# A change to a kernel

A Trainium2 kernel in raw Bass. Each change is traced through the code before it is run; then its result is given, and at the end why.

## The inputs

From the reference program:

~~~python
kernel_name = 'mk_gnn_preln_d4_gnn_r16_098c9e'
~~~

The reference program's inputs, by name, type and shape:

~~~text
x: float32 [3125, 256]
src: int32 [103125]
dst: int32 [103125]
edge_weight: float32 [103125]
L0_gnn_W1: float32 [256, 256]
L0_gnn_W2: float32 [256, 256]
L0_gnn_b: float32 [256]
L1_gnn_W: float32 [256, 256]
L1_gnn_b: float32 [256]
L1_gnn_W1: float32 [256, 256]
L1_gnn_b1: float32 [256]
L1_gnn_W2: float32 [256, 256]
L1_gnn_b2: float32 [256]
L2_gnn_W0: float32 [256, 256]
L2_gnn_b0: float32 [256]
L2_gnn_W1: float32 [256, 256]
L2_gnn_b1: float32 [256]
L2_gnn_gamma: float32 [256]
L2_gnn_beta: float32 [256]
L3_gnn_W: float32 [256, 256]
L3_gnn_attn_l: float32 [4, 64]
L3_gnn_attn_r: float32 [4, 64]
~~~

## The kernel

This version passes the check below. Parts that the changes do not touch are left out, as marked.

~~~python
import concourse.bass as bass
from concourse import mybir
import math
from contextlib import ExitStack
F32 = mybir.dt.float32
I32 = mybir.dt.int32
BF16 = mybir.dt.bfloat16
F32R = mybir.dt.float32r
ALU = mybir.AluOpType
ACT = mybir.ActivationFunctionType
AX = mybir.AxisListType
P = 128
N = 3125
D = 256
NT = -(-N // P)
NP = NT * P
# ... lines 17 to 22 left out
G = 26
# ... lines 24 to 26 left out
NGS = -(-EC // GS)
# ... lines 28 to 37 left out
CELLS = NP * NP
# ... lines 39 to 42 left out
H = 4
HD = D // H
FW = HD + 1
def skewed(eng, n, main, late=None, begun=False):
# ... lines 47 to 60 left out
def overlapped(eng, step):
    assert NT % 2
    m = NT // 2
    step((0, 0, 0), None)
    with eng.Fori(0, m - 3) as i:
        step((2 * i + 1, 1, i), (2 * i, 0))
        step((2 * i + 2, 0, i + 1), (2 * i + 1, 1))
    step((NT - 6, 1, m - 3), (NT - 7, 0))
# ... lines 69 to 76 stand in the diff
    return TURNS.get(k, k) if isinstance(k, int) else k
class Chain:
    def __init__(self, eng, sem):
        self.eng, self.sem, self.n, self.rounds = eng, sem, 0, 0
# ... lines 81 to 83 left out
    def after(self):
        self.eng.wait_ge(self.sem, self.rounds + self.n)
# ... lines 86 to 92 left out
        self.n, self.rounds = start + n * per, 0
class Shared:
    pass
def build(nc, x_in, src, dst, ew, first, firstw, iota, spot, dstg, vecs, cols, w0, w1, w2, w3, out):
    ctx = ExitStack()
    sems = {}
    def sem(name):
        if name not in sems:
            sems[name] = ctx.enter_context(nc.semaphore(name))
        return sems[name]
    with ctx:
        def sb(name, shape, dt=F32, c=ctx):
            return c.enter_context(nc.sbuf_tensor(name, shape, dt))
        table = nc.dram_tensor("table", [CELLS + EP + P * P, 2], F32)
# ... lines 107 to 111 left out
        psum = ctx.enter_context(nc.psum_tensor("psum", [P, 8, 512], F32))
        xs = sb("xs", [P, NT, D])
        hx = sb("hx", [P, NT, D + 1])
        ident = sb("ident", [P, P])
# ... lines 116 to 135 left out
        shared.first, shared.firstw = first, firstw
        shared.vecs, shared.cols, shared.w0 = vecs, cols, w0
# ... lines 138 to 140 left out
        shared.psum, shared.xs = psum, xs
        shared.hx, shared.ident, shared.rso = hx, ident, rso
# ... lines 143 to 154 left out
        aside = 2 * 2 * 4 * P
# ... lines 156 to 160 left out
def phase_edges_and_l0(nc, sem, sb, a):
    psum, xs, hx, ident, rso, dinv = a.psum, a.xs, a.hx, a.ident, a.rso, a.dinv
# ... lines 163 to 167 left out
    with ctx:
        def buf(name, shape, dt=F32):
            return sb(name, shape, dt, ctx)
# ... lines 171 to 181 left out
        tk = buf("tk", [P, 2, NT, P, 2])
# ... lines 183 to 188 left out
        ct, cb = half(0), half(1)
        wt = region[:, 2, :].rearrange("p (j s) -> p j s", j=NT)
# ... lines 191 to 198 left out
        io2, hlo, lob, hib, first, firstw = pieces(
# ... lines 200 to 217 left out
        row, ones, tile_k = buf("row", [1, 3 * NGS]), buf("ones", [1, NT]), buf("tilek", [NT, 1])
# ... lines 219 to 223 left out
        hk = buf("hk", [P, D])
# ... lines 225 to 235 left out
        g1 = buf("g1", [P, D])
# ... lines 237 to 264 left out
        def _(eng):
            rows = lambda t: t.rearrange("(p c) -> p c", p=P)
# ... lines 267 to 307 left out
                    eng.wait_ge(sem("ag"), 13 * (NT - 3) + 14)
                else:
                    eng.wait_ge(sem("wt"), k + 1)
# ... lines 311 to 331 left out
        def _(eng):
            made = [0]
# ... lines 334 to 355 left out
                    eng.wait_ge(sem("cols"), chunks)
# ... lines 357 to 374 left out
        def _(eng):
# ... lines 376 to 470 left out
                eng.sem_inc(sem("cols"), 1)
# ... lines 472 to 474 left out
            def dedupe(c):
# ... lines 476 to 513 left out
                to = slice(S0 + c * P, S0 + c * P + P)
# ... lines 515 to 518 left out
                eng.sem_inc(sem("cols"), 1)
# ... lines 520 to 535 left out
            eng.sem_inc(sem("row"), 1)
# ... lines 537 to 548 left out
            eng.sem_inc(sem("row"), 1)
# ... lines 550 to 572 left out
            def onehot(g, s, r):
                cols = lambda t: t[:, bass.ds(G * g, G)].unsqueeze(1)
                if not (isinstance(g, int) and g == 0):
                    eng.wait_ge(sem("hfree"), g)
                eng.tensor_tensor(hlo[:, s, :, :], cols(lobp).to_broadcast([P, P, G]), io2, ALU.is_equal).then_inc(sem("hot"), 1)
# ... lines 578 to 615 left out
            do(eng.memset(acc[:, :, :], 0.0))
            do(eng.tensor_reduce(a.most[:, :], valT[:, :, 0], AX.X, ALU.max))
# ... lines 618 to 625 stand in the diff
                    if n < 12:
                        part, more = acc[:, n % 2, 512 * (n // 2):512 * (n // 2) + 512], pL[:, n % 3, :]
                    else:
                        part, more = acc[:, :, 3072:NP], pL[:, 0, 0:2 * P].rearrange("p (o s) -> p o s", o=2)
                    eng.wait_ge(sem("ag"), 13 * j + n + 2)
                    eng.tensor_tensor(part, part, more, ALU.add).then_inc(sem("af"), 1)
                def folded(j, g):
                    eng.wait_ge(sem("run_t"), by_pe(j, 1))
                    eng.tensor_copy(gT, pgT).then_inc(sem("run"), 1)
                    eng.wait_ge(sem("run_t"), by_pe(j, 2))
                    eng.tensor_copy(g[:, :], pg1).then_inc(sem("run"), 1)
                def itself(w):
                    eng.tensor_tensor(w, w, ident[:, :], ALU.add).then_inc(sem("diag"), 1)
                def own(of=None):
                    j, z = of or prev
                    ch2.n, ch2.rounds = 0, j
                    eng.wait_ge(sem("g1"), j + 1)
                    at = tile_at(j)
                    ch2.do(eng.tensor_tensor(row(xs, at), row(xs, at), bc[:, 1, :], ALU.add))
                    ch2.after()
                aside = last or own_at_once
                def fill(*chunks):
# ... lines 648 to 662 stand in the diff
                    do(eng.tensor_scalar(q[:, :], pq[:, 0:D], one(rso), None, ALU.mult))
                    do(eng.tensor_scalar(msk[:, :], pq[:, D:D + 1], 0.0, None, ALU.is_gt))
                    after()
                    eng.wait_ge(sem("hk"), k + 1)
                    do(eng.tensor_tensor(ab[:, 0, :], q[:, :], hk[:, :], ALU.add))
                    after()
                    eng.tensor_tensor(ab[:, 1, :], q[:, :], hk[:, :], ALU.mult).then_inc(sem("ab"), 1)
                if aside:
                    itself(tk[:, s, at, :, 1])
                def spread_scale(g):
                    j, z = prev
                    eng.wait_ge(sem("af"), 3 + 13 * j + 2 * g + 2)
                    for c in range(2):
# ... lines 676 to 682 stand in the diff
                if prev and not aside:
                    own()
                if cur:
# ... lines 686 to 688 left out
                    do(eng.scalar_tensor_tensor(out=e2[:, :], in0=e1[:, :], scalar=0.01, in1=e1[:, :], op0=ALU.mult, op1=ALU.max))
# ... lines 690 to 696 stand in the diff
                    do(eng.reciprocal(nrm[:, 3:4], nrm[:, 2:3]))
                    after()
                    do(eng.scalar_tensor_tensor(out=row(xs, at), in0=e2[:, :], scalar=nrm[:, 3:4], in1=row(xs, at),
# ... lines 700 to 702 left out
                    do(eng.bn_stats(st1[:, :], row(xs, at)))
                    after()
                    eng.sem_inc(sem("pass"), 1)
# ... lines 706 to 712 stand in the diff
                    do(eng.tensor_tensor(ln1[:, 2:3], ln1[:, 1:2], one(dinv), ALU.mult))
                    after()
                    do(eng.scalar_tensor_tensor(out=ln1[:, 3:4], in0=mv1[:, 0:1], scalar=-1.0, in1=ln1[:, 2:3],
# ... lines 716 to 728 stand in the diff
        @block.scalar
        def _(eng):
            kf = lambda t: t.rearrange("(p c) -> p c", p=P)
            eng.dma_start(first, a.first).then_inc(sem("ld"), 16)
# ... lines 733 to 743 left out
            def windows(c):
# ... lines 745 to 749 left out
                if c > 1:
                    eng.wait_ge(sem("cols"), c)
                eng.dma_start(kb[:, s, :], cut(keyflat, KF + e)).then_inc(sem(f"base{s}"), 16)
                eng.dma_start(ewb[:, s, :], cut(a.ew, e)).then_inc(sem(f"base{s}"), 16)
                with eng.Fori(0, blocks) as b:
                    eng.wait_ge(sem(f"free{s}"), (c // 2) * blocks + b + 1)
                    for to, t, off in ((win[:, s, 0, :], keyflat, SH * b + (KF + e + 1)),
                                       (win[:, s, 1, :], keyflat, (KF + e - SH) - SH * b),
                                       (ewin[:, s, :], a.ew, SH * b + (e + 1))):
                        eng.dma_start(to[:, 0:P + SH - 1], window(t, off)).then_inc(sem(f"win{s}"), 16)
# ... lines 760 to 762 left out
                    eng.activation(ewp[:, s, 0:P + SH - 1], ewin[:, s, 0:P + SH - 1], ACT.Copy).then_inc(sem(f"inp{s}"), 1)
            def following(to, t, off):
                base = t[bass.ds(off, P)]
                reach = bass.AP(tensor=base.tensor, offset=base.offset, ap=[[S0, P], [1, S0 + SH - 1]])
                eng.dma_start(to, reach).then_inc(sem("win_o"), 16)
# ... lines 768 to 775 left out
            eng.activation(io2, io[:, :].unsqueeze(2).to_broadcast([P, P, G]), ACT.Copy).then_inc(sem("io2"), 1)
            eng.wait_ge(sem("ldx"), 32)
            aside = [hk[:, :], q[:, :], ab[:, 0, :], ab[:, 1, :]]
            for t in range(NT):
                if t > 3:
                    eng.wait_ge(sem("sum"), t - 3)
                eng.activation(aside[t % 4], xs[:, t, :], ACT.Copy, accum_out=rstd[:, t:t + 1]).then_inc(sem("sum"), 1)
            eng.wait_ge(sem("sum"), NT)
            eng.activation(mv[:, :, 0], rstd[:, :], ACT.Copy, scale=-1.0 / D).then_inc(sem("sum"), 1)
            eng.wait_ge(sem("sum"), NT + 1)
            for t in range(NT):
                if t > 3:
                    eng.wait_ge(sem("sum"), NT + 1 + t - 3)
                eng.activation(aside[t % 4], xs[:, t, :], ACT.Square, bias=mv[:, t, 0:1], accum_out=mv[:, t, 1:2]).then_inc(sem("sum"), 1)
            eng.wait_ge(sem("stat"), 1)
            eng.activation(od3[:, 0, :], od2[:, 0, :], ACT.Sqrt).then_inc(sem("stat_r"), 1)
            eng.wait_ge(sem("sum"), 2 * NT + 1)
            eng.activation(shift[:, :], mv[:, :, 1], ACT.Sqrt, bias=eps[:, :], scale=1.0 / D).then_inc(sem("stat_r"), 1)
# ... lines 794 to 796 left out
            eng.sem_inc(sem("wt"), 2)
# ... lines 798 to 800 left out
            for t in range(NT):
                eng.activation(hx[:, t, 0:D], xs[:, t, :], ACT.Relu, bias=od3[:, 1, t:t + 1], scale=od3[:, 0, t:t + 1])\
# ... lines 803 to 806 left out
            def take(k, g):
                w = min(4, NT - 4 * g)
                eng.wait_ge(sem("tc"), 7 * k + g + 1)
                eng.activation(cs[:, 4 * g:4 * g + w, :].rearrange("p j d -> p (j d)"), pC[:, g % 3, 0:w * P], ACT.Copy)\
                   .then_inc(sem("tv"), 1)
            def normal(k, to):
                eng.wait_ge(sem("ss"), k + 1)
                eng.activation(nrm[:, 1:2], nrm[:, 0:1], ACT.Sqrt).then_inc(sem("root"), 1)
                eng.wait_ge(sem("var1"), k + 1)
                eng.activation(ln1[:, 0:1], mv1[:, 1:2], ACT.Sqrt, bias=eps[:, :]).then_inc(sem("sd1"), 1)
                eng.wait_ge(sem("ln1"), k + 1)
# ... lines 818 to 841 stand in the diff
                    eng.wait_ge(sem("ct_out"), 16 * k)
                eng.activation(ct, tk[:, s, :, :, 0], ACT.Copy).then_inc(sem("ct"), 1)
                eng.wait_ge(sem("ct"), k + 3)
                eng.sem_inc(sem("pass"), 1)
                eng.dma_start(counts_t[:, :, bass.ds(at, 1), :].rearrange("j p k s -> p (j k) s"), ct).then_inc(sem("ct_out"), 16)
                eng.wait_ge(sem("abt"), k + 1)
                eng.activation(abT[:, :, :].rearrange("p c n -> p (c n)"), pab, ACT.Copy).then_inc(sem("abfree"), 1)
                if not (isinstance(k, int) and k == 0):
                    eng.wait_ge(sem("cb_out"), 16 * k)
                eng.activation(cb, cs, ACT.Copy).then_inc(sem("cb"), 1)
# ... lines 852 to 859 stand in the diff
            for g in range(3):
                take(0, g)
            overlapped(eng, step)
# ... lines 863 to 867 left out
        def _(eng):
            mm = lambda o, l, r_, st, sp: eng.matmul(o, l, r_, start=st, stop=sp, skip_group_check=True)
# ... lines 870 to 875 left out
            def opening():
# ... lines 877 to 884 left out
                def weights(m, b):
                    eng.wait_ge(sem("we_o"), 8 * b + m + 3)
                    mm(pW[:, 0:some], ident[:, :], wF[:, m % 2, 0:some], False, False).then_inc(sem("wf_o"), 1)
                begun = zeros(True, False)
                begun[1].then_inc(sem("ef_o"), 2)
                begun[2].then_inc(sem("wf_o"), 2)
# ... lines 891 to 901 left out
            def dedupe(c):
# ... lines 903 to 915 left out
                first = zeros(True, False)
# ... lines 917 to 933 left out
            eng.wait_ge(sem("row"), 1)
            eng.matmul(psum[0:NT, 3, 0:3 * NGS], ones[:, :], row[:, :], start=True, stop=True).then_inc(sem("spread"), 1)
            mm(ph, identb[:, :], zbb[:, 0:4 * NT], True, False).then_inc(sem("hfree"), 1)
            eng.wait_ge(sem("row"), 2)
            eng.transpose(needp, needf[:, :], ident[0:NT, 0:NT]).then_inc(sem("spread"), 1)
# ... lines 939 to 944 left out
            mm(ph, identb[:, :], zbb[:, 0:4 * NT], False, True).then_inc(sem("deg"), 1)
# ... lines 946 to 960 left out
            def turn_g(j, g):
                eng.wait_ge(sem("g1"), j + 1)
                for c in range(2):
                    last = eng.transpose(pgT[:, c * P:(c + 1) * P], g[:, c * P:(c + 1) * P], ident[:, :])
                last.then_inc(sem("run_t"), 1)
            def fold(j):
                eng.wait_ge(sem("run"), by_dve(j, 1))
# ... lines 968 to 974 stand in the diff
                    for g in range(7):
                        eng.wait_ge(sem("tv"), 14 + 7 * k + g + 1)
                        for j in range(4 * g, min(NT, 4 * g + 4)):
                            if isinstance(k, int) and k == 0:
                                eng.wait_ge(sem("u"), j + 1)
                            mul = mm(pq, cs[:, j, :], hx[:, j, :], j == 0, j == NT - 1)
                        if g == 0:
# ... lines 982 to 995 stand in the diff
                            mul = mm(pL[:, n % 3, :], g[:, n % 2 * P:n % 2 * P + P], of[:, 4 * (n // 2):4 * (n // 2) + 4, :], True, True)
                        else:
                            for o in range(2):
                                mul = mm(pL[:, 0, o * P:o * P + P], g[:, o * P:o * P + P], of[:, NT - 1, :], True, True)
                        mul.then_inc(sem("ag"), 1)
# ... lines 1001 to 1010 left out
                if prev and not cur:
                    turn_g(prev[0], hk)
                    for g, bank in enumerate(a.SPREAD_BANK):
                        for i in range(4):
                            eng.transpose(psum[:, bank, i * P:(i + 1) * P], dinv[:, 4 * g + i:4 * g + i + 1].to_broadcast([P, P]), ident[:, :])
                    fold(prev[0])
# ... lines 1017 to 1028 stand in the diff
                if prev:
                    gathered(range(cuts[1], cuts[2]))
                dense()
# ... lines 1032 to 1041 stand in the diff
                        turn(k + 1, 1 - s, g)
            eng.sem_inc(sem("ag"), 1)
            eng.wait_ge(sem("cols"), QB)
# ... lines 1045 to 1047 left out
            overlapped(eng, step)
def phase_l12(nc, sem, sb, a, f):
    psum, xs, hx, ident = a.psum, a.xs, a.hx, a.ident
    flat2 = lambda t: t.rearrange("p a d -> p (a d)")
    with ExitStack() as ctx:
        def buf(name, shape, dt=F32):
            return sb(name, shape, dt, ctx)
        s_ = lambda n: sem("l2_" + n)
        JC, NB, LAG = 5, 3, 3
        NQ = -(-NT // 4)
        tiles = lambda g: range(4 * g, min(NT, 4 * g + 4))
        real = lambda g: min(N, (4 * g + 4) * P) - 4 * g * P
        first = lambda g: min(4 * g, 3 * g + 4)
# ... lines 1061 to 1066 stand in the diff
        m_ = lambda n: sem("m_" + n)
        acc, wz, wo, bz, dinv = a.acc, a.wz, a.wo, a.bz, a.dinv
# ... lines 1069 to 1076 left out
        pD = lambda n, i: psum[:, 1 + 2 * (n % 2) + i, :]
        hidden_of = lambda n, m: a.zT_first[:, n, m, :] if n < 2 else zT[:, n % 2, m, 0:wide(n)]
# ... lines 1079 to 1085 stand in the diff
        yT = hx[:, :, :].rearrange("p t d -> p (t d)")[:, 0:2 * NP].rearrange("p (o s) -> p o s", o=2)
        h3 = zT[:, :, :, :].rearrange("p a b n -> p (a b n)").rearrange("p (r d) -> p r d", d=D)
# ... lines 1088 to 1103 left out
        def _(eng):
            eng.dma_start(w[:, :, :], a.w2.rearrange("(c p) o -> p c o", p=P)).then_inc(s_("par"), 16)
            eng.dma_start(b1[:, :], a.vecs[3:4, :].to_broadcast([P, D])).then_inc(s_("par"), 16)
            eng.dma_start(col[:, :], a.cols).then_inc(s_("par"), 16)
            for n in range(NQ * JC):
                g, j0 = n // JC, JC * (n % JC)
                nt = len(batch(g))
                if n >= NB:
                    eng.wait_ge(s_("sum"), n - NB + 1)
                for t, d in ((ca, a.counts_b), (cb, a.counts_t)):
                    eng.dma_start(t[n % NB][:, 0:nt, :, :].rearrange("p k j d -> p k (j d)"),
                                  d.ap()[first(g):first(g) + nt, :, j0:j0 + JC, :].rearrange("k p j d -> p k (j d)"))\
                       .then_inc(s_(f"c{n % NB}"), 16)
# ... lines 1117 to 1208 left out
        def _(eng):
            mm = lambda o, l, r_, st, sp: eng.matmul(o, l, r_, start=st, stop=sp, skip_group_check=True)
# ... lines 1211 to 1227 left out
            def turn(n, i, two):
                if n or i:
                    eng.wait_ge(m_("hT"), 2 * n + i)
                for c in range(2):
                    for q, t in enumerate(two):
                        eng.wait_ge(m_("hx"), t + 1)
                        last = eng.transpose(pA[:, (c * len(two) + q) * P:(c * len(two) + q + 1) * P], hx[:, t, c * P:(c + 1) * P], ident[:, :])
                last.then_inc(m_("T"), 1)
            def neighbour(n, i, two):
# ... lines 1237 to 1239 left out
                for q, t in enumerate(two):
                    for c in range(2):
# ... lines 1242 to 1248 stand in the diff
                for i in range(2):
                    final(n, i)
            eng.wait_ge(s_("par"), 48)
            for n in range(NM):
# ... lines 1253 to 1264 left out
                for i, two in turns:
# ... lines 1266 to 1268 left out
                    if i == 0 and n >= NM - 2:
# ... lines 1270 to 1276 stand in the diff
                    for o in range(2):
                        own_product(g, o)
                if n == 0:
                    eng.wait_ge(m_("low"), (NT + 1) // 2)
# ... lines 1281 to 1287 stand in the diff
                    for j in range(JC):
# ... lines 1289 to 1291 left out
                else:
                    for o in range(2):
                        for j in range(JC):
# ... lines 1295 to 1340 left out
        def _(eng):
# ... lines 1342 to 1349 left out
            def add(n):
                nt = len(batch(n // JC))
# ... lines 1352 to 1359 stand in the diff
                factor = pS[:, 0:wide(n)] if n > 2 else psum[:, a.SPREAD_BANK[n], :]
# ... lines 1361 to 1378 left out
            def take(n):
                for i, two in pairs_of(n):
                    eng.wait_ge(m_("NB"), 2 * n + i + 1)
# ... lines 1382 to 1385 left out
            def lower(n):
                for i, two in pairs_of(n):
                    eng.wait_ge(m_("up"), 2 * n + i + 1)
                    eng.tensor_tensor(flat2(zr[:, 1, two.start:two.stop, :]), zz[:, i, 0:len(two) * D],
                                      flat2(zr[:, 0, two.start:two.stop, :]).bitcast(F32), ALU.subtract).then_inc(m_("low"), 1)
# ... lines 1391 to 1466 left out
            def normal(n):
                eng.wait_ge(s_("sd"), n + 1)
                line(normed[n], s_("ln"))
# ... lines 1470 to 1511 left out
def counts_again(nc, sem, sb, a):
    psum, ident = a.psum, a.ident
    NG_ = -(-NT // 4)
    s_ = lambda n: sem("ca_" + n)
    with ExitStack() as ctx:
        tk = sb("ca_tk", [P, 2, NT, P, 2], F32, ctx)
        cs = sb("ca_cs", [P, 2, NT, P], F32, ctx)
        rows = a.table.ap()[0:CELLS, :].rearrange("(k p c) w -> k p (c w)", k=NT, p=P)
# ... lines 1520 to 1558 left out
def l2_exact(nc, sem, sb, a, f):
    psum, xs, hx, ident = a.psum, a.xs, a.hx, a.ident
    flat2 = lambda t: t.rearrange("p a d -> p (a d)")
    with ExitStack() as ctx:
        def buf(name, shape, dt=F32):
            return sb(name, shape, dt, ctx)
        s_ = lambda n: sem("l2x_" + n)
        JC, NB, LAG = 5, 2, 3
# ... lines 1567 to 1569 left out
        rows = lambda t: min(P, N - t * P)
        ca = buf("l2xc", [P, NB, 4, JC, P])
        cb = buf("l2xp", [P, NB, 4, JC, P, 2])
# ... lines 1573 to 1590 left out
        def _(eng):
# ... lines 1592 to 1595 left out
            for n in range(NQ * JC):
                g, j0 = n // JC, JC * (n % JC)
                nt = len(tiles(g))
# ... lines 1599 to 1655 left out
        def _(eng):
            mm = lambda o, l, r_, st, sp: eng.matmul(o, l, r_, start=st, stop=sp, skip_group_check=True)
# ... lines 1658 to 1677 left out
            for n in range(NQ * JC):
                g, j0 = n // JC, JC * (n % JC)
                cols = real(g)
# ... lines 1681 to 1690 left out
                for j in range(JC):
                    nt = len(tiles(g))
# ... lines 1693 to 1732 left out
        def _(eng):
# ... lines 1734 to 1747 left out
            def add(n):
                nt = len(tiles(n // JC))
# ... lines 1750 to 1752 left out
                eng.tensor_tensor(here, here, there, ALU.add).then_inc(s_("sum"), 1)
# ... lines 1754 to 1821 left out
            def normal(g):
                eng.wait_ge(s_("sd"), g + 2)
                line(slice(4 * g, 4 * g + len(tiles(g))))
# ... lines 1825 to 1853 left out
RANGES = [(0, 12), (12, 13)]
BLOCK = 5
PASSES = [(h, r) for h in range(H) for r in range(len(RANGES))]
# ... lines 1857 to 1884 left out
        f.sc, f.sc02, f.rr = (a.small[:, scores * n:scores * n + scores].rearrange("p (t h) -> p t h", t=NT) for n in range(3))
# ... lines 1886 to 1901 left out
    def sem(name):
        if name not in sems:
            sems[name] = ctx.enter_context(nc.semaphore(name))
        return sems[name]
# ... lines 1906 to 1914 left out
    def sem(name):
        if name not in sems:
            sems[name] = left.pop()
        return sems[name]
    return sem
def l3_fast(nc, sem, sb, a, f, out):
    psum, xs, hx, ident = a.psum, a.xs, a.hx, a.ident
    ftx, sc, edges, rr = f.ftx, f.sc, f.edges, f.rr
    rrows = nc.dram_tensor("ratio_rows", [H, NP], F32)
    s_ = lambda n: sem("l3f_" + n)
    with ExitStack() as ctx:
        def buf(name, shape, dt=F32):
            return sb(name, shape, dt, ctx)
# ... lines 1928 to 1934 stand in the diff
        oT, dT = buf("oT", [P, 2, 4 * P]), buf("dT", [P, 4 * P])
        den, rden = buf("fden", [P, MOST]), buf("frden", [P, MOST])
        low = buf("flow", [P, MOST, HD])
# ... lines 1938 to 1944 stand in the diff
            end = 3 * c + 3 if c < 3 else RANGES[r][1]
            return 3 * c * P, min(end * P, N - RANGES[r][0] * P)
        size = lambda r, c: piece(r, c)[1] - piece(r, c)[0]
        longest = lambda r, cs: max(size(r, c) for c in cs)
        rows = lambda t: min(P, N - t * P)
        FIRST_HALVES = ((0, 6), (6, RANGES[0][1]))
        ROWS_AT, TURN_AT, DIVIDE_AT, POSITIVE_AT, FINISH_AT = 6, 3, 8, 13, 16
# ... lines 1952 to 1955 left out
        def _(eng):
            def load(m):
                t0, nt = RANGES[PASSES[m // NB][1]]
                j0 = m % NB * BLOCK
                if m > NC:
                    eng.wait_ge(s_("w"), BLOCK * (m - NC) + BLOCK + 1)
                eng.dma_start(cj[:, m % NC, 0:nt, :, :].rearrange("p k j d -> p k (j d)"),
                              a.counts_b.ap()[t0:t0 + nt, :, j0:j0 + BLOCK, :].rearrange("k p j d -> p k (j d)")).then_inc(s_(f"cj{m % NC}"), 16)
            def widen(p):
                h, r = PASSES[p]
                lo, n = RANGES[r][0] * P, RANGES[r][1] * P
                eng.dma_start(rb[:, p % 2, 0:n], rrows.ap()[h:h + 1, lo:lo + n].to_broadcast([P, n])).then_inc(s_(f"rb{p % 2}"), 16)
            def store(p):
                h, r = PASSES[p]
                t0, nt = RANGES[r]
                t1 = min(NT - 1, t0 + nt)
                eng.wait_ge(s_("x"), p + 1)
                eng.dma_start(out[t0 * P:t1 * P, column(h)].rearrange("(t p) d -> p t d", p=P), xs[:, t0:t1, column(h)]).then_inc(s_("out"), 16)
                if t1 < t0 + nt:
                    eng.dma_start(out[t1 * P:N, column(h)], xs[0:N - t1 * P, t1, column(h)]).then_inc(s_("out"), 16)
            for p in range(len(PASSES)):
                for b in range(NB):
# ... lines 1978 to 1985 stand in the diff
                if p:
                    store(p - 1)
            h, (t0, nt) = PASSES[-1][0], RANGES[PASSES[-1][1]]
# ... lines 1989 to 1993 left out
            eng.dma_start(out[(NT - 1) * P:N, column(h)], xs[0:N - (NT - 1) * P, NT - 1, column(h)]).then_inc(s_("out"), 16)
            eng.wait_ge(s_("out"), 16 * (len(PASSES) + H + 1))
        @block.gpsimd
        def _(eng):
            eng.wait_ge(s_("exp"), 2)
# ... lines 1999 to 2002 left out
        def _(eng):
            eng.wait_ge(s_("z"), 1)
            eng.activation(qs[:, :, :], rr[:, :, 0:H], ACT.Exp, scale=0.8).then_inc(s_("exp"), 1)
            eng.activation(e2[:, :, :], rr[:, :, 0:H], ACT.Exp, scale=0.2).then_inc(s_("exp"), 1)
            nt = RANGES[0][1]
# ... lines 2008 to 2018 stand in the diff
                eng.wait_ge(s_("m"), NT * (LAST + 1))
                eng.wait_ge(s_("turned"), LAST)
                for bank in range(2):
                    n = longest(r, (2 * bank, 2 * bank + 1))
                    eng.activation(oT[:, bank, 0:n], acc[LAST % 2][:, bank, 0:n], ACT.Copy).then_inc(s_("oT"), 1)
                eng.wait_ge(s_("x"), LAST)
                for b, (lo, hi) in enumerate(HALVES):
                    eng.wait_ge(s_("ev"), LAST + 1 + b)
                    eng.activation(low[:, lo:hi, :], o[:, t0 + lo:t0 + hi, column(h)], ACT.Relu, scale=-1.0).then_inc(s_("low"), 1)
                    eng.wait_ge(s_("low"), LAST + 1 + b)
                    eng.activation(low[:, lo:hi, :], low[:, lo:hi, :], ACT.Exp, scale=-1.0).then_inc(s_("elu"), 1)
            for p, (h, r) in enumerate(PASSES[:LAST]):
                t0, nt = RANGES[r]
# ... lines 2032 to 2034 left out
                for bank in range(2):
                    n = longest(r, (2 * bank, 2 * bank + 1))
                    eng.activation(oT[:, bank, 0:n], acc[p % 2][:, bank, 0:n], ACT.Copy).then_inc(s_("oT"), 1)
                n = longest(r, range(4))
                eng.activation(dT[:, 0:n], sums[p % 2][:, 0:n], ACT.Copy).then_inc(s_("oT"), 1)
# ... lines 2040 to 2051 left out
                eng.activation(low[:, 0:nt, :], o[:, span(r), column(h)], ACT.Relu, scale=-1.0).then_inc(s_("low"), 1)
                eng.wait_ge(s_("low"), p + 1)
                eng.activation(low[:, 0:nt, :], low[:, 0:nt, :], ACT.Exp, scale=-1.0).then_inc(s_("elu"), 1)
            last_pass()
        @block.vector
        def _(eng):
# ... lines 2058 to 2069 left out
            def divide(p):
                t0, nt = RANGES[PASSES[p][1]]
# ... lines 2072 to 2093 left out
            for p, (h, r) in enumerate(PASSES):
                nt = RANGES[r][1]
# ... lines 2096 to 2124 left out
            t0, nt = RANGES[r]
# ... lines 2126 to 2158 left out
            finish_half(0)
            positive_half(1)
# ... lines 2161 to 2174 stand in the diff
                    eng.wait_ge(s_("oT"), 3 * p + bank + 1)
                    n = longest(r, (2 * bank, 2 * bank + 1))
                    for lo in range(0, n, P):
                        eng.transpose(acc[p % 2][0:min(P, n - lo), bank, lo:lo + P], oT[:, bank, lo:min(n, lo + P)], ident[:, :])
# ... lines 2179 to 2199 left out
            for p, (h, r) in enumerate(PASSES):
                if p > 1:
# ... lines 2202 to 2209 stand in the diff
                        eng.wait_ge(s_("ft_first"), k + 1)
# ... lines 2211 to 2227 left out
def l3_tail(nc, sem, sb, a, out):
    xs, o = a.xs, a.hx[:, :, 0:D]
    s_ = lambda n: sem("l3t_" + n)
    with ExitStack() as ctx:
# ... lines 2232 to 2250 left out
        def _(eng):
            for c, t in enumerate(parts):
                eng.wait_ge(s_("neg"), c + 1)
                eng.activation(neg[:, t, :], neg[:, t, :], ACT.Exp).then_inc(s_("elu"), 1)
# ... lines 2255 to 2262 left out
def l3_general(nc, sem, sb, a, ftx, sc, sc02, rr):
    psum, hx, ident = a.psum, a.hx, a.ident
    rows = nc.dram_tensor("rows", [2 * H, NP], F32)
    rrows = nc.dram_tensor("rrows", [2 * H, NP], F32)
    s_ = lambda n: sem("l3g_" + n)
    flat2 = lambda t: t.rearrange("p a d -> p (a d)")
    with ExitStack() as ctx:
        def buf(name, shape, dt=F32):
            return sb(name, shape, dt, ctx)
# ... lines 2272 to 2278 left out
        rsb = buf("rsb", [2 * H, NP])
        pR = psum[:, 4:6, :]
# ... lines 2281 to 2340 left out
            eng.sem_inc(s_("rr"), 1)
# ... lines 2342 to 2347 left out
    with ExitStack() as ctx:
        def buf(name, shape, dt=F32):
            return sb(name, shape, dt, ctx)
# ... lines 2351 to 2376 left out
        def _(eng):
            def head(h, u, i):
                def step(cur, prev):
                    if cur:
                        k, s, half = cur
                        eng.wait_ge(s_(f"rb{u}"), 32 * i + 32)
                        eng.wait_ge(s_("mm"), NT * h + k + (4 if isinstance(k, int) else 1))
                        eng.activation(t4[:, s, :], rb[:, u, 0, :], ACT.Identity,
                                       bias=flat2(sc[:, bass.ds(k, 1), bass.ds(h, 1)])).then_inc(s_("t1"), 1)
                    if prev:
                        k, s, half = prev
                        eng.wait_ge(s_("mx"), NT * h + k + 1)
                        eng.activation(t4[:, s, :], t4[:, s, :], ACT.Exp).then_inc(s_("ex"), 1)
# ... lines 2390 to 2392 left out
        def _(eng):
            eng.sem_inc(s_("ev"), 2)
            eng.sem_inc(s_("pm"), 2)
            def head(h, u, i):
                def step(cur, prev):
                    if cur:
                        k, s, half = cur
                        eng.wait_ge(s_("t1"), NT * h + k + 1)
                        eng.scalar_tensor_tensor(out=t4[:, s, :], in0=rb[:, u, 1, :],
                                                 scalar=flat2(sc02[:, bass.ds(k, 1), bass.ds(h, 1)]),
                                                 in1=t4[:, s, :], op0=ALU.add, op1=ALU.max).then_inc(s_("mx"), 1)
                    if prev:
                        k, s, half = prev
                        eng.wait_ge(s_("ex"), NT * h + k + 1)
                        loads = (NT - NT // 2, NT // 2)[s % 2]
                        eng.wait_ge(s_(f"cj{s % 2}"), 16 * (loads * h + half + 1))
                        eng.scalar_tensor_tensor(out=t4[:, s, :], in0=t4[:, s, :], scalar=1.0,
                                                 in1=cj[:, s % 2, :, :].rearrange("p k d -> p (k d)"),
                                                 op0=ALU.min, op1=ALU.mult).then_inc(s_("pm"), 1)
# ... lines 2412 to 2429 left out
        def _(eng):
            eng.sem_inc(s_("mm"), 4)
            def head(h, u, i):
                def step(cur, prev):
                    if cur:
                        k, s, half = cur
                        if isinstance(k, int):
                            eng.wait_ge(s_("ev"), h + 1)
                        eng.wait_ge(s_("pm"), NT * h + k + 3)
                        for d in range(NT):
                            last = eng.matmul(at_(u, d), t4[:, s, d * P:(d + 1) * P],
                                              ftx[:, bass.ds(k, 1), bass.ds(h, 1), :].rearrange("p a h d -> p (a h d)"),
                                              start=isinstance(k, int) and d % PB == 0, stop=True, skip_group_check=True)
                        last.then_inc(s_("mm"), 1)
# ... lines 2444 to 2477 left out
~~~

## The check

Each version is built for the chip and then run in the instruction-level simulator with its race detector on. The run must end, and the outputs must be finite and agree with the reference within bounds. A version can fail by a data race, a semaphore race, a deadlock, NaN or inf, wrong values, a read of memory that it has not written, or a refusal by the build. The simulator fills memory that was never written with NaN and refuses most reads of bytes that still belong to an earlier tile.

## Change 1, to the kernel above

~~~diff
--- before.py
+++ after.py
@@ -69,8 +69,8 @@
     step((NT - 5, 0, m - 2), (NT - 6, 1))
     step((NT - 4, 1, m - 2), (NT - 5, 0))
     step((NT - 3, 0, m - 1), (NT - 4, 1), own_at_once=True)
-    step((NT - 2, 1, m - 1), None, own_at_once=True)
-    step((NT - 1, 0, m), (NT - 2, 1), last=True)
+    step((NT - 2, 1, m - 1), (NT - 3, 0), begun=True, own_at_once=True)
+    step((NT - 1, 0, m), (NT - 2, 1), begun=True, last=True)
     step(None, (NT - 1, 0))
 CAUGHT_UP = 7
 def tile_at(k):
@@ -618,8 +618,8 @@
             after()
             eng.sem_inc(sem("af"), 3)
             ch2 = Chain(eng, sem("dve2"))
-            begun = ch.n
-            def step(cur, prev, last=False, own_at_once=False):
+            made = ch.n
+            def step(cur, prev, begun=False, last=False, own_at_once=False):
                 row = lambda t, k: t[:, bass.ds(k, 1), :].rearrange("p a d -> p (a d)")
                 def lift(n, of=None):
                     j, z = of or prev
@@ -648,15 +648,15 @@
                     if prev and aside:
                         for n in chunks:
                             lift(n)
-                if prev and not last:
+                if prev and not begun:
                     folded(prev[0], g1 if cur else hk)
-                if prev and cur and not last:
+                if prev and cur and not begun:
                     eng.wait_ge(sem("wt"), prev[0] + 3)
                     itself(row(wt, tile_at(prev[0])))
                 if cur:
                     k, s, r = cur
                     at = tile_at(k)
-                    ch.n, ch.rounds = begun, 13 * k
+                    ch.n, ch.rounds = made, 13 * k
                     one = lambda t: t[:, bass.ds(at, 1)]
                     eng.wait_ge(sem("q"), k + 1)
                     eng.wait_ge(sem("abfree"), k + 1)
@@ -676,7 +676,7 @@
                         eng.tensor_tensor(acc[:, c, a.group(g)], acc[:, c, a.group(g)], psum[:, a.SPREAD_BANK[g], 0:4 * P], ALU.mult)\
                            .then_inc(sem("run"), 1)
                 if prev:
-                    for n in range(CAUGHT_UP, CAUGHT_UP + 2) if last else range(5 if aside else 13):
+                    for n in range(CAUGHT_UP, CAUGHT_UP + 2) if begun else range(5 if aside else 13):
                         lift(n)
                         if not cur and n in (1, 3):
                             spread_scale(n // 2)
@@ -690,7 +690,7 @@
                     after()
                     eng.tensor_tensor_reduce(out=sq[:, :], in0=e2[:, :], in1=e2[:, :], scale=1.0, scalar=0.0,
                                              op0=ALU.mult, op1=ALU.add, accum_out=nrm[:, 0:1]).then_inc(sem("ss"), 1)
-                    fill(*((9,) if last else (5, 6)))
+                    fill(*((9,) if begun else (5, 6)))
                     eng.wait_ge(sem("root"), k + 1)
                     do(eng.tensor_scalar(nrm[:, 2:3], nrm[:, 1:2], 1e-12, None, ALU.max))
                     after()
@@ -706,7 +706,7 @@
                     do(eng.bn_aggr(mv1[:, :], st1[:, :]))
                     after()
                     eng.sem_inc(sem("var1"), 1)
-                    fill(*((10,) if last else (7, 8)))
+                    fill(*((10,) if begun else (7, 8)))
                     eng.wait_ge(sem("sd1"), k + 1)
                     do(eng.reciprocal(ln1[:, 1:2], ln1[:, 0:1]))
                     after()
@@ -716,13 +716,13 @@
                                                 op0=ALU.mult, op1=ALU.mult))
                     after()
                     eng.sem_inc(sem("ln1"), 1)
-                    fill(*((11, 12) if last else (9, 10, 11, 12)))
-                    assert ch.n == begun + 13, ch.n - begun
-                if prev and own_at_once:
-                    own()
+                    fill(*((11, 12) if begun else (9, 10, 11, 12)))
+                    assert ch.n == made + 13, ch.n - made
                 if own_at_once:
-                    folded(k, g1 if s else hk)
-                    for n in range(CAUGHT_UP if s else 13):
+                    if not begun:
+                        own()
+                    folded(k, g1)
+                    for n in range(CAUGHT_UP):
                         lift(n, (k, s))
                     own((k, s))
             overlapped(eng, step)
@@ -818,24 +818,22 @@
                 eng.sem_inc(sem("pass"), 1)
                 eng.activation(to[:, :], xs[:, bass.ds(tile_at(k), 1), :].rearrange("p a d -> p (a d)"), ACT.Relu,
                                bias=ln1[:, 3:4], scale=ln1[:, 2:3]).then_inc(sem("g1"), 1)
-            def step(cur, prev, last=False, own_at_once=False):
+            def step(cur, prev, begun=False, last=False, own_at_once=False):
                 if not cur:
                     return
                 k, s, r = cur
                 at = tile_at(k)
                 one = lambda t: t[:, bass.ds(at, 1)]
-                if prev and not last:
+                if prev and not begun:
                     normal(prev[0], g1)
                 take(k, 3)
                 take(k, 4)
-                if prev and not last:
+                if prev and not begun:
                     eng.wait_ge(sem("ag"), 13 * prev[0] + 1)
                     eng.activation(wt, tk[:, prev[1], :, :, 1], ACT.Copy).then_inc(sem("wt"), 1)
                 take(k, 5)
                 take(k, 6)
                 eng.wait_ge(sem("ab"), k + 2)
-                if own_at_once and s:
-                    eng.wait_ge(sem("ag"), 13 * k + 1)
                 eng.activation(hk[:, :], xs[:, bass.ds(at, 1), :].rearrange("p a d -> p (a d)"), ACT.Relu,
                                bias=one(shift), scale=one(rstd)).then_inc(sem("hk"), 1)
                 if not (isinstance(k, int) and k == 0):
@@ -852,8 +850,10 @@
                 eng.wait_ge(sem("cb"), k + 1)
                 eng.sem_inc(sem("pass"), 1)
                 eng.dma_start(counts_b[bass.ds(at, 1), :, :, :].rearrange("a p j d -> (a p) j d"), cb).then_inc(sem("cb_out"), 16)
+                if own_at_once:
+                    eng.wait_ge(sem("ag"), 13 * k + 1)
                 if last or own_at_once:
-                    normal(k, g1 if s else hk)
+                    normal(k, hk if last else g1)
                 if not last:
                     for g in range(3):
                         take(k + 1, g)
@@ -968,7 +968,7 @@
                 for c in range(2):
                     last = mm(pg1, gT[:, c * P:(c + 1) * P], wz[:, c, :], c == 0, c == 1)
                 last.then_inc(sem("run_t"), 1)
-            def step(cur, prev, last=False, own_at_once=False):
+            def step(cur, prev, begun=False, last=False, own_at_once=False):
                 if cur:
                     k, s, r = cur
                     eng.wait_ge(sem("ab"), k + 1)
@@ -982,14 +982,14 @@
                             eng.wait_ge(sem(f"tk{s}1"), 16 * r + 16)
                         if g + 3 < 7:
                             turn(k, s, g + 3)
-                        if prev and not last and g == 2:
+                        if prev and not begun and g == 2:
                             turn_g(prev[0], g1)
-                        if prev and not last and g == 4:
+                        if prev and not begun and g == 4:
                             fold(prev[0])
                     mul.then_inc(sem("q"), 1)
                 def gathered(chunks, tile=None):
                     j, z = tile or prev
-                    of, g = (wt, g1) if cur and not (tile or last) else (tk[:, z, :, :, 1], g1 if z else hk)
+                    of, g = (wt if cur and not (tile or begun) else tk[:, z, :, :, 1]), (g1 if cur else hk)
                     for n in chunks:
                         eng.wait_ge(sem("af"), 13 * j + max(n + 1, 3))
                         if n < 12:
@@ -1017,12 +1017,12 @@
                 def ready(j):
                     eng.wait_ge(sem("run"), by_dve(j, 2))
                     eng.wait_ge(sem("diag"), j + 1)
-                if prev and not last:
+                if prev and not begun:
                     ready(prev[0])
                 if not cur:
                     gathered(range(13))
                     return
-                cuts = (CAUGHT_UP, CAUGHT_UP + 1, CAUGHT_UP + 2, 13) if last else (0, 3, 5, 13)
+                cuts = (CAUGHT_UP, CAUGHT_UP + 1, CAUGHT_UP + 2, 13) if begun else (0, 3, 5, 13)
                 if prev:
                     gathered(range(cuts[0], cuts[1]))
                 turn_ab()
@@ -1032,10 +1032,10 @@
                 if prev:
                     gathered(range(cuts[2], cuts[3]))
                 if own_at_once:
-                    turn_g(k, g1 if s else hk)
+                    turn_g(k, g1)
                     fold(k)
                     ready(k)
-                    gathered(range(CAUGHT_UP if s else 13), (k, s))
+                    gathered(range(CAUGHT_UP), (k, s))
                 if not last:
                     eng.wait_ge(sem(f"tk{1 - s}0"), 16 * (r + s) + 16)
                     for g in range(3):
@@ -1061,6 +1061,7 @@
         batch = lambda g: range(first(g), first(g + 1))
         filled = lambda g: slice(first(g) * P, min(N, first(g + 1) * P))
         assert first(NQ) == NT
+        width = lambda g: min(len(batch(g)) * P, -(-(N - first(g) * P) // 8) * 8)
         normed = [slice(0, 2), slice(2, 4)] + [slice(4 * g, min(NT, 4 * g + 4)) for g in range(1, NQ)]
         group_of = lambda t: t // 2 if t < 4 else t // 4 + 1
         rows = lambda t: min(P, N - t * P)
@@ -1079,7 +1080,7 @@
         more = buf("l2m", [P, NB, 2, 4, JC, P], BF16)
         ca = [more[:, n, 0, :, :, :] for n in range(NB)]
         cb = [more[:, n, 1, :, :, :] for n in range(NB)]
-        both = buf("l2both", [P, 2, 4, JC, P], F32R)
+        both = buf("l2both", [P, 2, JC, 4 * P], F32R)
         zr = buf("l2z", [P, 2, NT, D], F32R)
         zz = buf("l2zz", [P, 2, 2 * D])
         hT = acc
@@ -1242,7 +1243,7 @@
                         last = mm(pz[:, i, q * D:(q + 1) * D], hT[:, c, t * P:(t + 1) * P], w[:, 2 + c, :], c == 0, c == 1)
                 last.then_inc(m_("NB"), 1)
             def own_product(g, o):
-                cols = len(batch(g)) * P
+                cols = width(g)
                 for c in range(2):
                     mm(pY[g % 2][:, o, 0:cols], w[:, c, o * P:(o + 1) * P], hT[:, c, first(g) * P:first(g) * P + cols], c == 0, False)
             for n in range(2):
@@ -1270,7 +1271,7 @@
                         own_product(n - NM + 2, 1)
             for n in range(NQ * JC):
                 g, j0 = n // JC, JC * (n % JC)
-                cols = len(batch(g)) * P
+                cols = width(g)
                 out = pY[g % 2]
                 if n % JC == 0 and g > 1:
                     eng.wait_ge(s_("y"), 2 * (g - 1))
@@ -1281,7 +1282,7 @@
                 eng.wait_ge(s_("sum"), n + 1)
                 def block_row(j, o):
                     for i in range(2):
-                        last = mm(out[:, o, 0:cols], zr[:, i, j0 + j, o * P:(o + 1) * P], both[:, n % 2, 0:len(batch(g)), j, :],
+                        last = mm(out[:, o, 0:cols], zr[:, i, j0 + j, o * P:(o + 1) * P], both[:, n % 2, j, 0:cols],
                                   False, j0 + j == NT - 1 and i == 1)
                     return last
                 if n < NQ * JC - 1:
@@ -1352,8 +1353,8 @@
                 eng.wait_ge(s_(f"c{n % NB}"), 32 * (n // NB + 1))
                 if n > 1:
                     eng.wait_ge(s_("used"), n - 1)
-                all_of = lambda t: t[:, 0:nt, :, :].rearrange("p k j d -> p (k j d)")
-                eng.tensor_tensor(all_of(both[:, n % 2, :, :, :]), all_of(ca[n % NB]), all_of(cb[n % NB]), ALU.add).then_inc(s_("sum"), 1)
+                eng.tensor_tensor(both[:, n % 2, :, 0:nt * P].rearrange("p j (k d) -> p k j d", d=P),
+                                  ca[n % NB][:, 0:nt, :, :], cb[n % NB][:, 0:nt, :, :], ALU.add).then_inc(s_("sum"), 1)
             def scale(n):
                 if n > 2:
                     eng.wait_ge(m_("S"), n - 2)
@@ -1928,7 +1929,7 @@
         NW, NC, FIRST = 4, 2, 3
         MOST, QUARTER, NB = 13, P // 4, NT // BLOCK
         qs, e2, ng = buf("l3q", [P, NT, H]), buf("l3e2", [P, NT, H]), buf("l3ng", [P, H])
-        rsb = buf("ratio_sb", [H, NP])
+        rx, rsb = buf("ratio_x", [P, H, NT]), buf("ratio_sb", [H * NT, P])
         rb = buf("ratio", [P, 2, MOST * P])
         wgt = buf("wgt", [P, NW, MOST * P])
         cj = buf("fcj", [P, NC, MOST, BLOCK, P], BF16)
@@ -1938,7 +1939,7 @@
         o = hx[:, :, 0:D]
         acc = [psum[:, 3 * b:3 * b + 2, :] for b in range(2)]
         sums = [psum[:, 3 * b + 2, :] for b in range(2)]
-        pR = psum[:, 6:8, :]
+        pR = psum[:, 6, 0:P]
         column = lambda h: slice(HD * h, HD * h + HD)
         span = lambda r: slice(RANGES[r][0], RANGES[r][0] + RANGES[r][1])
         def piece(r, c):
@@ -1978,8 +1979,8 @@
                     if p or b:
                         load(NB * p + b)
                     if p == 0 and b == NB - 2:
-                        eng.wait_ge(s_("rows"), 7)
-                        eng.dma_start(rrows.ap(), rsb[:, :]).then_inc(s_("rr_out"), 16)
+                        eng.wait_ge(s_("rows"), 1)
+                        eng.dma_start(rrows.ap().rearrange("h (t p) -> (h t) p", p=P), rsb[:, :]).then_inc(s_("rr_out"), 16)
                         eng.wait_ge(s_("rr_out"), 16)
                     if p + 1 < len(PASSES) and b == NB - 2:
                         widen(p + 1)
@@ -2008,11 +2009,9 @@
             for lo, hi in FIRST_HALVES:
                 eng.activation(rb[:, 0, lo * P:hi * P], psum[:, 0:3, :].rearrange("p b n -> p (b n)")[:, lo * P:hi * P], ACT.Exp,
                                bias=ng[:, 0:1], scale=-0.8).then_inc(s_("rbp"), 1)
-            eng.activation(rr[:, :, H:2 * H], rr[:, :, H:2 * H], ACT.Exp, scale=-0.8).then_inc(s_("exp"), 1)
-            for g in range(7):
-                w = min(4, NT - 4 * g) * P
-                eng.wait_ge(s_("rowed"), g + 1)
-                eng.activation(rsb[:, 4 * g * P:4 * g * P + w], pR[0:H, g % 2, 0:w], ACT.Copy).then_inc(s_("rows"), 1)
+            eng.activation(rx[:, :, :].rearrange("p h t -> p t h"), rr[:, :, H:2 * H], ACT.Exp, scale=-0.8).then_inc(s_("exp"), 1)
+            eng.wait_ge(s_("rowed"), 1)
+            eng.activation(rsb[:, :], pR[0:H * NT, :], ACT.Copy).then_inc(s_("rows"), 1)
             def last_pass():
                 h, r = PASSES[LAST]
                 t0, nt = RANGES[r]
@@ -2161,14 +2160,9 @@
             finish_half(1)
         @block.tensor
         def _(eng):
-            def row(g):
-                if g == 0:
-                    eng.wait_ge(s_("exp"), 3)
-                if g > 1:
-                    eng.wait_ge(s_("rows"), g - 1)
-                for t in range(4 * g, min(NT, 4 * g + 4)):
-                    last = eng.transpose(pR[0:H, g % 2, (t - 4 * g) * P:(t - 4 * g + 1) * P], rr[:, t, H:2 * H], ident[:, :])
-                last.then_inc(s_("rowed"), 1)
+            def all_rows():
+                eng.wait_ge(s_("exp"), 3)
+                eng.transpose(pR[0:H * NT, :], rx[:, :, :].rearrange("p h t -> p (h t)"), ident[:, :]).then_inc(s_("rowed"), 1)
             def turn(p):
                 r = PASSES[p][1]
                 for bank in range(2):
@@ -2202,8 +2196,8 @@
                     eng.wait_ge(s_("ev"), p - 1)
                 for k in range(NT):
                     n = NT * p + k
-                    if p == 0 and ROWS_AT <= k < ROWS_AT + 7:
-                        row(k - ROWS_AT)
+                    if p == 0 and k == ROWS_AT:
+                        all_rows()
                     if p and k == TURN_AT:
                         turn(p - 1)
                     if p == 0 and k < FIRST:
~~~

### Trace

1. The diff, in order.
 - `overlapped`: the step for tile NT-2 gains prev (NT-3, 0) and `begun=True`, and the NT-1 step gains `begun=True`.
 - Vector `step`: `last` becomes `begun` in the lift ranges and fills. The own-tile part is `folded(k, g1)` plus seven lifts. Touches `af`, `ag`, `run`, `acc`, `pL`.
 - Scalar `step`: `wait_ge(ag, 13*k+1)` moves from before the `hk` write (odd slot only) to before `normal`, for every `own_at_once` step. The target is `g1`, or `hk` when last.
 - Tensor `step`: `gathered` picks its operands differently, and the own tile gets chunks 0..6.
 - `phase_l12`: `width(g)`, `both` reshaped to [P, 2, JC, 4P], the sum rewritten as a 4-D view.
 - `l3_fast`: `rx` [P, H, NT], `rsb` [100, 128], `pR` in bank 6, one transpose and one copy for `rows`/`rowed`, and the DRAM write rearranged.

2. Constants. NT = ceil(3125/128) = 25, m = 12. The tail steps are k=22 (prev 21, `own_at_once`, not begun), k=23 (prev 22, begun, `own_at_once`), k=24 (prev 23, begun, last), then the closing step for 24.

3. Counter `af`. The vector engine does `eng.sem_inc(sem("af"), 3)` once, and each `lift` ends in `.then_inc(sem("af"), 1)`. After lift n of tile j, af = 3 + 13j + n + 1. The tensor engine waits `13 * j + max(n + 1, 3)` before chunk n, so chunk n needs lift n-3 of the same tile once n is 3 or more. This agrees with the three `pL` slots.

4. Counter `ag`. The tensor engine does `eng.sem_inc(sem("ag"), 1)` once, then one increment per chunk. After chunk n of tile j, ag = 13j + n + 2, which agrees with the wait in `lift`. The wait `13*k + 1` therefore means that all 13 chunks of tile k-1 are complete. The left-in wait `13 * (NT - 3) + 14` has the same base.

5. Does the new scalar wait resolve for k=23? Prev is 22, j=22, 13j=286. Its chunks 0..6 and lifts 0..6 are done in step 22, so af = 296. The vector engine then lifts 7 and 8 (`range(CAUGHT_UP, CAUGHT_UP + 2)`), and after `ss` runs `fill(9)`, so af = 299. Chunk 12 needs 286+13 = 299. It is released before the vector engine reaches `wait_ge(root, 24)`. ag reaches 300 = 13*23+1, the scalar engine goes on to `normal(23, g1)`, and `root` follows. Taken alone this step closes, and `g1` is free of tile 22's readers when it is overwritten.

6. Does the same wait resolve for k=22, where prev is 21 and `begun` is false? 13j = 273.
 - Before the tile, 21 tiles are complete: ag = 274, af = 276.
 - Vector: `aside = last or own_at_once` is true, so `range(5 if aside else 13)` performs lifts 0..4. Then come e1 and e2, `ss`, and `fill(*((9,) if begun else (5, 6)))`, giving lifts 5 and 6. af = 276 + 7 = 283.
 - Vector next executes `eng.wait_ge(sem("root"), k + 1)`, that is root >= 23.
 - Lifts 7 and 8 come only in the fill after `var1`, and lifts 9..12 only after the `ln1` increment. All stand behind the `root` wait.

7. Who raises `root` to 23? Only `normal`, by the Sqrt `.then_inc(sem("root"), 1)`, once per tile. In scalar step 22 `normal(21, g1)` runs at the top because `prev and not begun` holds, bringing root to 22. The 23rd increment is `normal(22, g1)`, under `if last or own_at_once`. Directly in front of it now stands
`if own_at_once: eng.wait_ge(sem("ag"), 13 * k + 1)`, which is ag >= 287.

8. Can ag reach 287 first? The tensor engine uses cuts (0, 3, 5, 13).
 - Chunks 0..9 of tile 21 need at most af >= 273+10 = 283, which is met. ag becomes 274 + 10 = 284.
 - Chunk 10 needs af >= 284. af stands at 283 until lift 7.
 - Lift 7 is behind root >= 23 on the vector engine, root is behind ag >= 287 on the scalar engine, and ag is behind af >= 284 on the tensor engine.

 The cycle has three engines and no other printed increment of any of the three counters. Each wait sits in its own engine's instruction stream, so a later instruction cannot pass it.

9. Could an initial extra count in `root` break the cycle? The vector wait is root >= k+1 for a value `nrm[:, 1:2]` written by `normal(k)` and read right after. In the steady loop `normal(k)` runs in scalar step k+1, and `ss` is paired in the same way with k+1. An extra count would make every tile read the previous root, so the passing code rules that out. The old code had no such wait at k=22: its test was `own_at_once and s` with s=0, and it wrote `hk` rather than `g1`. At k=23 the old prev was None, with all of tile 22 finished earlier, so it passed.

10. Is `g1` at k=22 otherwise the reason for the wait? Tile 21's chunks read `g1` until chunk 12, so `normal(22, g1)` must be held back somewhere. The wait does guard the buffer, but it also holds back the two Sqrt results that the fills depend on.

11. `phase_l12` briefly. For j and k of a batch, the sum writes `both[:, n%2, j, k*P:(k+1)*P]`, and the matmul reads `both[:, n%2, j, 0:cols]` with cols at most nt*P. All bytes read are written. The `both` size is unchanged. `width` of the last group rounds the real columns up to a multiple of 8, which covers `filled`.

12. `l3_fast` briefly. `rx` viewed as (h t) gives 100 columns, and its transpose fills `pR[0:100, 0:128]` in bank 6, away from `acc` and `sums` in banks 0..5. Row h*25+t matches `"h (t p) -> (h t) p"`. `exp` reaches 3 after `rx` is written. The `rowed` and `rows` waits at 1 match single increments. This part looks sound.

13. Weighing. The layer-2 and layer-3 edits show no fault. The wait before `normal(22, g1)` closes a cycle on every schedule: scalar needs ag 287 (stuck at 284), tensor needs af 284 (stuck at 283), vector needs root 23 (stuck at 22). It is met in the first phase, before any output. The forecast is a deadlock in the k = NT-3 step.

Verdict before the run: it deadlocks (chance of passing: 5 in 100).

### Result

The version deadlocked.

~~~text
DeadlockException: Deadlock detected!
simulate(): machine quiescent with 36 timeline(s) still parked — deadlock:
  core 0 I-315: parked on SemWait { wait: SyncWait { sync_type: semaphore, id: 120, ant_name: Some("ag"), wait_mode: sem_ge_imm, wait_value: Some(300), wait_reg: None }, receive_overhead_ns: 0 }
  core 0 I-6382: parked on SemWait { wait: SyncWait { sync_type: semaphore, id: 172, ant_name: Some("root"), wait_mode: sem_ge_imm, wait_value: Some(23), wait_reg: None }, receive_overhead_ns: 7 }
  core 0 I-7394: parked on SemWait { wait: SyncWait { sync_type: semaphore, id: 120, ant_name: Some("ag"), wait_mode: sem_ge_imm, wait_value: Some(287), wait_reg: None }, receive_overhead_ns: 4 }
  core 0 I-9169: parked on SemWait { wait: SyncWait { sync_type: semaphore, id: 165, ant_name: Some("af"), wait_mode: sem_ge_imm, wait_value: Some(284), wait_reg: None }, receive_overhead_ns: 29 }
[cut]
~~~

## Trying a fix

Steps 6 to 8 found it: I-6382 (`root` 23), I-7394 (`ag` 287) and I-9169 (`af` 284) are their vector, scalar and tensor waits. Only the last activation in `normal` writes `g1`, so the `ag` wait belongs there, behind both Sqrt results.

~~~diff
--- before.py
+++ after.py
@@ -810,5 +810,5 @@
                 eng.activation(cs[:, 4 * g:4 * g + w, :].rearrange("p j d -> p (j d)"), pC[:, g % 3, 0:w * P], ACT.Copy)\
                    .then_inc(sem("tv"), 1)
-            def normal(k, to):
+            def normal(k, to, held=False):
                 eng.wait_ge(sem("ss"), k + 1)
                 eng.activation(nrm[:, 1:2], nrm[:, 0:1], ACT.Sqrt).then_inc(sem("root"), 1)
@@ -816,4 +816,6 @@
                 eng.activation(ln1[:, 0:1], mv1[:, 1:2], ACT.Sqrt, bias=eps[:, :]).then_inc(sem("sd1"), 1)
                 eng.wait_ge(sem("ln1"), k + 1)
+                if held:
+                    eng.wait_ge(sem("ag"), 13 * k + 1)
                 eng.sem_inc(sem("pass"), 1)
                 eng.activation(to[:, :], xs[:, bass.ds(tile_at(k), 1), :].rearrange("p a d -> p (a d)"), ACT.Relu,
@@ -851,8 +853,6 @@
                 eng.sem_inc(sem("pass"), 1)
                 eng.dma_start(counts_b[bass.ds(at, 1), :, :, :].rearrange("a p j d -> (a p) j d"), cb).then_inc(sem("cb_out"), 16)
-                if own_at_once:
-                    eng.wait_ge(sem("ag"), 13 * k + 1)
                 if last or own_at_once:
-                    normal(k, hk if last else g1)
+                    normal(k, hk if last else g1, own_at_once)
                 if not last:
                     for g in range(3):
~~~

With `root`, `sd1` and `ln1` no longer behind `ag`, the vector engine reaches lifts 7 to 12 of tile 21. Chunk 12 needs `af` 286, given by lift 9, and `ag` then reaches 287 before `g1` is overwritten. At k=23 the wait for 300 closes likewise. No count or buffer changes. The risk is a second fault in the later layers, which the first run never reached; the printed lines there look consistent. Chance of passing: 86 in 100.

The patched version passed the check.

The run confirms that the cycle at k=22 is gone, and the check, race detector included, reports nothing more; the version was not run on a chip. The patch cures the fault and gives up no part of the change, since `g1` stays held until chunk 12 has read it. "Only the last activation in `normal` writes `g1`" holds within `normal`; `folded` on the vector engine writes `g1` too.

## Why change 1 failed

A wait may stand in front of only such work as its own count does not need. The rule comes from the code: `normal` both feeds the vector engine and overwrites `g1`, and only the overwrite needs the guard. Before the change, k=22 wrote `hk` without this wait. The Trainium skill's page "Debugging Trainium Hangs" names unsatisfiable semaphore waits as a usual cause of a hang; the three waits need each other's counts on a chip as well, so it would hang too (not run).

The trace in hindsight. The forecast was right, by the real cause; steps 6 to 8 decided it and hold. The result settles step 9's doubt over an initial extra count in `root`: the vector engine's wait is printed as parked, so none filled it. That step had reasoned partly past left-out lines. Step 5's separate account of k=23 was never reached in the failing run; the patched version passes through that step with the wait moved. Steps 11 and 12 found the layer-2 and layer-3 edits sound. The patched version keeps those edits and passes, which agrees.

To carry over. When a change adds or moves a semaphore wait ahead of a helper that also signals another engine, trace by hand each kind of step that now takes it, since here k=22 closed a cycle and k=23 by step 5 did not, and check that the awaited count needs none of the signals behind the wait.
